# A change to a kernel

A Trainium2 kernel in Tile for eight cores. Each change is traced through the code before it is run; then its result is given, and at the end why.

## The inputs

From the reference program:

~~~python
kernel_name = 'mk_decoder_postln_d1_seqx_r8_0b9aef'
~~~

The reference program's inputs, by name, type and shape, before any split over the cores:

~~~text
x: bfloat16 [16, 256, 128]
ctx_1024: bfloat16 [16, 1601, 128]
L0_attn_Wr: bfloat16 [128, 128]
L0_attn_Wk: bfloat16 [128, 128]
L0_attn_Wv: bfloat16 [128, 128]
L0_attn_Wo: bfloat16 [128, 128]
L0_attn_decay: bfloat16 [128]
L0_attn_ln_w: bfloat16 [128]
L0_xattn_Wq: bfloat16 [128, 1024]
L0_xattn_bq: bfloat16 [1024]
L0_xattn_Wk: bfloat16 [128, 1024]
L0_xattn_bk: bfloat16 [1024]
L0_xattn_Wv: bfloat16 [128, 1024]
L0_xattn_bv: bfloat16 [1024]
L0_xattn_Wo: bfloat16 [1024, 128]
L0_xattn_bo: bfloat16 [128]
L0_ffn_Wr: bfloat16 [128, 8]
L0_ffn_W1: bfloat16 [8, 128, 512]
L0_ffn_W2: bfloat16 [8, 512, 128]
~~~

## The kernel

This version passes the check below. Parts that the changes do not touch are left out, as marked.

~~~python
import ml_dtypes
import numpy as np
from concourse import mybir
import concourse.bass as bass
AF = mybir.ActivationFunctionType
OP = mybir.AluOpType
AX = mybir.AxisListType
BF = mybir.dt.bfloat16
F32 = mybir.dt.float32
U32 = mybir.dt.uint32
I32 = mybir.dt.int32
PSUM = bass.MemoryType.PSUM
P = 128
NU = 4
NCH = 13
H = 16
E = 8
LK = 1601
GROUPS = [list(range(8))]
DEN_MIN = 1e-25
DEN_MAX = 1e25
def input_shard_spec():
    return {}
def kernel(tc, ins, outs):
    nc = tc.nc
    out = outs[0]
    ident_np = np.eye(P, dtype=np.float32)
    bf_np = np.concatenate([ident_np, np.triu(np.ones((P, P), np.float32), 1)], axis=1).astype(ml_dtypes.bfloat16)
    consts_np = np.concatenate([ident_np, np.tile(np.arange(E, dtype=np.float32)[None], (P, 1))], axis=1)
    lower_np = np.repeat((np.arange(8)[None, :] < np.arange(8)[:, None]).astype(np.float32), E, axis=1)
    bf_d = nc.inline_tensor(bf_np, name="bf_tab")
    consts_d = nc.inline_tensor(consts_np, name="consts_tab")
    lower_d = nc.inline_tensor(lower_np, name="lower_tab")
    from contextlib import ExitStack
    with ExitStack() as es:
        sb = es.enter_context(tc.tile_pool(name="sb", bufs=1))
        wk = es.enter_context(tc.tile_pool(name="wk", bufs=2))
        ep = es.enter_context(tc.tile_pool(name="ep", bufs=8))
        hp = es.enter_context(tc.tile_pool(name="hp", bufs=8))
        psS = es.enter_context(tc.tile_pool(name="psS", bufs=2, space=PSUM))
        psO = es.enter_context(tc.tile_pool(name="psO", bufs=1, space=PSUM))
        psM = es.enter_context(tc.tile_pool(name="psM", bufs=3, space=PSUM))
        cvec = sb.tile([P, 2], BF, name="cvec")
        wa = sb.tile([P, 4, P], BF, name="wa")
        bfc = sb.tile([P, 2 * P], BF, name="bfc")
        nc.sync.dma_start(out=wa[:, 2, :], in_=ins["L0_attn_Wr"][:, :])
        nc.scalar.dma_start(out=wa[:, 0, :], in_=ins["L0_attn_Wk"][:, :])
        nc.scalar.dma_start(out=wa[:, 1, :], in_=ins["L0_attn_Wv"][:, :])
        nc.scalar.dma_start(out=bfc[:], in_=bf_d[:, :])
        nc.scalar.dma_start(out=cvec[:, 0:1], in_=ins["L0_attn_decay"][:].rearrange("(p o) -> p o", o=1))
        nc.scalar.dma_start(out=cvec[:, 1:2], in_=ins["L0_attn_ln_w"][:].rearrange("(p o) -> p o", o=1))
        pid = nc.sync.partition_id()
        xs = sb.tile([P, NU, P], BF, name="xs")
        def load_x(b):
            nc.sync.dma_start(
# ... lines 56 to 77 stand in the diff
        bo = sb.tile([1, P], BF, name="bo")
        wr = sb.tile([P, E], BF, name="wr")
        consts = sb.tile([P, P + E], F32, name="consts")
        lower = sb.tile([P, 64], F32, name="lower")
        w1 = sb.tile([P, E, 512], BF, name="w1")
        w2 = sb.tile([P, E, 4, P], BF, name="w2")
# ... lines 84 to 96 stand in the diff
        nc.sync.dma_start(out=bo[:], in_=ins["L0_xattn_bo"][:].rearrange("(o p) -> o p", o=1))
        nc.sync.dma_start(out=wr[:], in_=ins["L0_ffn_Wr"][:, :])
        nc.sync.dma_start(out=consts[:], in_=consts_d[:, :])
        nc.sync.dma_start(out=lower[:], in_=lower_d[bass.ds(pid, 1), :].to_broadcast([P, 64]))
        nc.sync.dma_start(out=w1[:], in_=ins["L0_ffn_W1"][:, :, :].rearrange("e d f -> d e f"))
        nc.sync.dma_start(out=w2[:], in_=ins["L0_ffn_W2"][:, :, :].rearrange("e (p c) d -> p e c d", c=4))
        identb = bfc[:, 0:P]
        ub = bfc[:, P:2 * P]
        identf = consts[:, 0:P]
        iota8 = consts[:, P:P + E]
        warm = sb.tile([P, 1], F32, name="warm")
        nc.vector.memset(warm[:], 0.0)
        nc.scalar.activation(warm[:], warm[:], AF.Tanh)
        onesb = sb.tile([P, P], BF, name="onesb")
# ... lines 111 to 119 stand in the diff
        nc.gpsimd.memset(meanb[:], 1.0 / 128)
        mhalf = sb.tile([P, 4], F32, name="mhalf")
        nc.gpsimd.memset(mhalf[:], -0.5)
        zf = sb.tile([P, 256], F32, name="zf")
        nc.gpsimd.memset(zf[:], 0.0)
        xT = sb.tile([P, NU * P], BF, name="xT")
        def x_turn(b, eng="dve"):
            pt = psM.tile([P, 1024], BF, tag="m", name="pt")
            for k in range(2):
                nc.tensor.transpose(pt[:, k * P:(k + 1) * P], xs[:, 2 * b + k, :], identb)
            if eng == "act":
                nc.scalar.copy(xT[:, b * 256:b * 256 + 256], pt[:, 0:256])
            else:
                nc.vector.tensor_copy(xT[:, b * 256:b * 256 + 256], pt[:, 0:256])
        asum = sb.tile([P, 4], F32, name="asum")
        s4 = sb.tile([P, 4], F32, name="s4")
        hs = sb.tile([P, 4], F32, name="hs")
        wq3 = sb.tile([P, 4, P], BF, name="wq3")
        waT = sb.tile([P, 4, P], BF, name="waT")
        def tern_scale(i0, i1):
            nc.vector.tensor_reduce(out=asum[:, i0:i1], in_=wa[:, i0:i1, :], axis=AX.X, op=OP.add, apply_absolute_value=True)
            nc.vector.tensor_scalar(s4[:, i0:i1], asum[:, i0:i1], 1.0 / 128, 1e-5, OP.mult, OP.max)
            nc.vector.tensor_scalar(hs[:, i0:i1], s4[:, i0:i1], 0.5, None, OP.mult)
        def tern_scale_act(i):
            aab = wk.tile([P, P], F32, tag="aab", name="aab")
            nc.scalar.activation(aab[:], wa[:, i, :], AF.Abs, accum_out=asum[:, i:i + 1])
            nc.gpsimd.tensor_scalar(s4[:, i:i + 1], asum[:, i:i + 1], 1.0 / 128, 1e-5, OP.mult, OP.max)
            nc.gpsimd.tensor_scalar(hs[:, i:i + 1], s4[:, i:i + 1], 0.5, None, OP.mult)
        negs = {}
        def tern_neg(i, eng=None):
            negs[i] = neg = wk.tile([P, P], BF, tag=f"neg{i}", name="neg")
            (eng or nc.vector).tensor_scalar(neg[:], wa[:, i, :], -2.0, s4[:, i:i + 1], OP.mult, OP.is_gt)
        def tern_pos(i):
            neg = negs[i]
            nc.vector.scalar_tensor_tensor(wq3[:, i, :], wa[:, i, :], hs[:, i:i + 1], neg[:], OP.is_gt, OP.subtract)
        def tern_turn(i0, i1, pool=psM, tag="m"):
            pt = pool.tile([P, 1024], BF, tag=tag, name="pt")
            for i in range(i0, i1):
                nc.tensor.transpose(pt[:, i * P:(i + 1) * P], wq3[:, i, :], identb)
            return pt
        def tern_put(pt, i0, i1):
            nc.vector.tensor_copy(waT[:, i0:i1, :].rearrange("p a b -> p (a b)"), pt[:, i0 * P:i1 * P])
# ... lines 162 to 171 left out
        def decay0():
            nc.vector.tensor_scalar(dec[:], dth[:], 0.5, 0.5, OP.mult, OP.add)
            nc.vector.tensor_scalar(decc[:], dec[:], 1e-7, None, OP.max)
        def decay_scan(eng):
            eng.tensor_tensor_scan(gs[:, 1:256], decc[:].to_broadcast([P, 255]), zf[:, 1:256], 1e10, OP.mult, OP.add)
# ... lines 177 to 183 left out
        def rwkv_kv_mm(b):
            pkv = psM.tile([P, 512], F32, tag="m", name="pkv")
# ... lines 186 to 188 left out
        def rwkv_r_mm(b):
            pr = psM.tile([P, 512], F32, tag="m", name="pr")
# ... lines 191 to 206 left out
        def rwkv_scan(b):
            kv, rth, rl = rws[b]
            st = wk.tile([P, 256], F32, tag="st", name="st")
            nc.vector.tensor_tensor_scan(st[:], decc[:].to_broadcast([P, 256]), kv[:], 0.0, OP.mult, OP.add)
            rws[b] = (st, rth, rl)
        def rwkv_z(b, k):
            st, rth, rl = rws[b]
            zz = wk.tile([P, P], BF, tag="zz", name="zz")
            nc.vector.scalar_tensor_tensor(zz[:], unit_of(rth, k), 1.0, unit_of(st, k), OP.add, OP.mult)
            nc.vector.tensor_tensor(zhi[2 * b + k][:], unit_of(rl, k), unit_of(st, k), OP.mult)
            nc.vector.tensor_tensor(zsq[2 * b + k][:], zz[:], zz[:], OP.mult)
        def ln_stats(src, tag=""):
            st6 = wk.tile([P, 6], F32, tag="st6" + tag, name="st6")
            nc.vector.bn_stats(st6[:], src)
# ... lines 221 to 223 left out
            nc.vector.tensor_scalar(ve[:], mv[:, 1:2], 1e-5, None, OP.add)
# ... lines 225 to 227 left out
        def ln_apply(dst, src, stats):
            mv, rstd = stats
            for d in dst:
                nc.vector.tensor_scalar(d, src, mv[:, 0:1], rstd[:], OP.subtract, OP.mult)
        x1 = [sb.tile([P, P], F32, name=f"x1_{u}") for u in range(NU)]
        x1y = [sb.tile([P, P], F32, name=f"x1y_{u}") for u in range(NU)]
        x1T = [sb.tile([P, P], BF, name=f"x1T_{u}") for u in range(NU)]
        x1bs = {}
        aos = {}
        def attn_mm(u):
            pa = psM.tile([P, 512], F32, tag="m", name="pa")
            nc.tensor.matmul(pa[:, P:P + 1], lhsT=zsq[u][:], rhs=meanb[:], start=True, stop=False)
            nc.tensor.matmul(pa[:, 0:P], lhsT=zhi[u][:], rhs=waT[:, 3, :], start=False, stop=True)
            ms = wk.tile([P, 1], F32, tag="ms", name="ms")
            nc.vector.tensor_scalar(ms[:], pa[:, P:P + 1], 1e-6, None, OP.add)
            rr = wk.tile([P, 1], F32, tag="rr", name="rr")
            nc.gpsimd.tensor_tensor(rr[:], ms[:], mhalf[:, 0:1], OP.pow)
            t0 = wk.tile([P, P], F32, tag="t0", name="t0")
            nc.vector.tensor_tensor(t0[:], pa[:, 0:P], sobc[:], OP.mult)
            aos[u] = (t0, rr)
        def attn_sum(u):
            t0, rr = aos[u]
            t2 = wk.tile([P, P], F32, tag="t2a", name="t2")
            nc.vector.scalar_tensor_tensor(t2[:], t0[:], rr[:], xs[:, u, :], OP.mult, OP.add)
            aos[u] = (t2, ln_stats(t2[:], "a"))
        def attn_norm_b(u):
            t2, stats = aos[u]
            x1bs[u] = wk.tile([P, P], BF, tag="x1b", name="x1b")
            ln_apply([x1bs[u][:]], t2[:], stats)
        def attn_norm_f(u):
            t2, stats = aos[u]
            ln_apply([x1[u][:]], t2[:], stats)
        def attn_norm(u):
            attn_norm_b(u)
            attn_norm_f(u)
        def attn_turn(u, mid=None):
            p2 = psM.tile([P, 1024], BF, tag="m", name="p2")
            nc.tensor.transpose(p2[:, 0:P], x1bs[u][:], identb)
# ... lines 266 to 293 stand in the diff
        def make_qbias(k):
# ... lines 295 to 303 stand in the diff
                if j < 12:
                    nc.gpsimd.memset(V[b][j][:, :, 64], 1.0)
# ... lines 306 to 336 stand in the diff
            pby = psM.tile([P, 512], F32, tag="m", name="pby")
            for c in range(8):
                nc.tensor.matmul(pby[0:1, 0:P], lhsT=bqv[:, 8 + c:9 + c], rhs=wo[:, c, :], start=(c == 0), stop=False)
            nc.tensor.matmul(pby[0:1, 0:P], lhsT=onesb[0:1, 0:1], rhs=bo[:], start=False, stop=True)
            nc.vector.tensor_copy(yrow[:], pby[0:1, 0:P])
        def make_ybias():
            pby = psM.tile([P, 512], F32, tag="m", name="pby")
            nc.tensor.matmul(pby[:, 0:P], lhsT=onesf[0:1, :], rhs=yrow[:], start=True, stop=True)
            nc.vector.tensor_copy(ybias[:], pby[:, 0:P])
        def x1_bias(u):
            nc.gpsimd.tensor_tensor(x1y[u][:], x1[u][:], ybias[:], OP.add)
        den = sb.tile([P, NU, H], F32, name="den")
        x2 = [sb.tile([P, P], F32, name=f"x2_{u}") for u in range(NU)]
        oh = [sb.tile([P, E], F32, name=f"oh_{u}") for u in range(NU)]
        ohb = [sb.tile([P, E], BF, name=f"ohb_{u}") for u in range(NU)]
        ptoks = [sb.tile([P, 2], F32, name=f"ptok{b}") for b in range(2)]
        rooms = [sb.tile([P, 2], F32, name=f"room{b}") for b in range(2)]
        ptok = [ptoks[u // 2][:, u % 2:u % 2 + 1] for u in range(NU)]
        room = [rooms[u // 2][:, u % 2:u % 2 + 1] for u in range(NU)]
        lowoh = [sb.tile([P, 8, E], F32, name=f"lowoh_{u}") for u in range(NU)]
        low3 = lower[:].rearrange("p (r e) -> p r e", e=E)
        tot0 = sb.tile([P, E], F32, name="tot0")
        left0 = sb.tile([P, E], F32, name="left0")
        acc = [sb.tile([P, P], F32, name=f"acc_{u}") for u in range(NU)]
        wrf = sb.tile([P, E], F32, name="wrf")
        obs = {}
        def finish_group(u, g, po):
            if (u, g) == (NU - 1, 3):
                o4 = po[:, 0:260].rearrange("p (h d) -> p h d", d=65)
            else:
                osb = wk.tile([P, 260], F32, tag="osb", name="osb")
                nc.vector.tensor_copy(osb[:], po[:, 0:260])
                o4 = osb[:].rearrange("p (h d) -> p h d", d=65)
            rd = wk.tile([P, 4], F32, tag="rd", name="rd")
            nc.vector.reciprocal(rd[:], o4[:, :, 64])
            ob = wk.tile([P, 4, 64], BF, tag="ob", name="ob")
            nc.vector.tensor_tensor(ob[:], o4[:, :, 0:64], rd[:].unsqueeze(2).to_broadcast([P, 4, 64]), OP.mult)
# ... lines 374 to 378 left out
        def turn_group(u, g):
            ob = obs.pop((u, g))
            p4 = psM.tile([P, 1024], BF, tag="m", name="p4")
            for k in range(2):
                nc.tensor.transpose(p4[:, k * P:(k + 1) * P], ob[:, 2 * k:2 * k + 2, :].rearrange("p a b -> p (a b)"), identb)
            nc.vector.tensor_copy(OTs[u][:, 2 * g:2 * g + 2, :].rearrange("p a b -> p (a b)"), p4[:, 0:2 * P])
        qTs, OTs, xTbs = {}, {}, {}
        def qgroup(u, g):
            if g == 0:
                qTs[u] = wk.tile([P, H, P], BF, tag="qT", name="qT")
            pq = psM.tile([P, 512], F32, tag="m", name="pq")
            for k in range(4):
                nc.tensor.matmul(pq[:, k * P:(k + 1) * P], lhsT=aw[:, 4 * g + k, :], rhs=x1T[u][:], start=(k == 0), stop=(k == 3))
            nc.vector.tensor_tensor(
                qTs[u][:, 4 * g:4 * g + 4, :], pq[:].rearrange("p (a b) -> p a b", a=4),
                qbias[:, 4 * g:4 * g + 4].unsqueeze(2).to_broadcast([P, 4, P]), OP.add,
            )
        def qgroup_split():
            qTs[0] = wk.tile([P, H, P], BF, tag="qT", name="qT")
            pqs = []
            for k in range(4):
                if k % 2 == 0:
                    pqs.append(psM.tile([P, 512], F32, tag="m", name="pq"))
                nc.tensor.matmul(pqs[-1][:, (k % 2) * P:(k % 2 + 1) * P], lhsT=aw[:, k, :], rhs=x1T[0][:], start=(k % 2 == 0), stop=(k % 2 == 1))
            nc.vector.tensor_tensor(
                qTs[0][:, 0:2, :], pqs[0][:, 0:256].rearrange("p (a b) -> p a b", a=2),
                qbias[:, 0:2].unsqueeze(2).to_broadcast([P, 2, P]), OP.add,
            )
            for k in range(2):
                nc.scalar.activation(qTs[0][:, 2 + k, :], pqs[1][:, k * P:(k + 1) * P], AF.Identity, bias=qbias[:, 2 + k:3 + k])
        pos = {}
        def scores(u, i, between):
            b = u // 2
            S = psS.tile([P, 1024], F32, tag="sc", name="S")
            bus = (2 * i, 2 * i + 1)
            for k, bu in enumerate(bus):
                g, j = divmod(bu, NCH)
                nc.tensor.matmul(
                    S[:, k * 512:(k + 1) * 512], lhsT=cT[b][:, j * P:(j + 1) * P],
# ... lines 418 to 424 left out
        def av(item):
            u, Et, k, bu = item
            b = u // 2
            g, j = divmod(bu, NCH)
            if j == 0:
                pos[g] = psO.tile([P, 512], F32, tag="o", name="po")
# ... lines 431 to 433 left out
            for h in range(4):
                nc.tensor.matmul(
                    po[:, h * 65:(h + 1) * 65], lhsT=Et[:, k * 512 + h * P:k * 512 + (h + 1) * P],
                    rhs=V[b][j][:, 4 * g + h, :], start=(j == 0 and h == 0), stop=(j == NCH - 1 and h == 3),
                )
            if j == NCH - 1:
                finish_group(u, g, po)
        pst = {}
        def post_sum(u):
            py = psM.tile([P, 512], F32, tag="m", name="py")
# ... lines 444 to 446 left out
            nc.vector.tensor_tensor(t2[:], py[:, 0:P], x1y[u][:], OP.add)
# ... lines 448 to 455 left out
        def x2_turn(u, mid=None, bf_first=False):
            p5 = psM.tile([P, 512], F32, tag="m", name="p5")
# ... lines 458 to 469 left out
        def route(u, gaps=()):
# ... lines 471 to 475 left out
            p6 = psM.tile([P, 512], F32, tag="m", name="p6")
# ... lines 477 to 495 left out
        def route_p(u):
            lg, nm = rts[u]
            ex = wk.tile([P, E], F32, tag="ex", name="ex")
            se = wk.tile([P, 1], F32, tag="se", name="se")
            nc.scalar.activation(ex[:], lg[:], AF.Exp, bias=nm[:], accum_out=se[:])
            nc.vector.reciprocal(ptok[u], se[:])
        def rank(b):
            p7 = psM.tile([P, 512], F32, tag="m", name="p7")
# ... lines 504 to 507 left out
            nc.tensor.matmul(p7[:, E:2 * E], lhsT=identb, rhs=ohb[2 * b][:], start=False, stop=True)
            for k in range(2):
                u = 2 * b + k
                rk = wk.tile([P, E], F32, tag=f"rk{k}", name="rk")
                if b == 0:
                    nc.vector.tensor_scalar(rk[:], p7[:, k * E:(k + 1) * E], -1.0, 512.0, OP.mult, OP.add)
# ... lines 514 to 518 left out
        def rank_own(b):
            for k in range(2):
                u = 2 * b + k
                rj = wk.tile([P, E], F32, tag="rj", name="rj")
                nc.vector.scalar_tensor_tensor(rj[:], rks[u][:], 1.0, oh[u][:], OP.mult, OP.mult, accum_out=room[u])
# ... lines 524 to 530 left out
        def ffn_acc(u, e, pz, dst=None, first=False):
            a = (acc[u] if dst is None else dst)[:]
            if e == 0 or first:
                nc.vector.tensor_scalar(a, pz[:, 0:P], oh[u][:, e:e + 1], None, OP.mult)
            else:
                nc.vector.scalar_tensor_tensor(a, pz[:, 0:P], oh[u][:, e:e + 1], a, OP.mult, OP.add)
        def ffn_mm1(u, e, dst):
            w1e = w1[:, e, :].rearrange("p (f c) -> p c f", c=4)
            for c in range(4):
                nc.tensor.matmul(dst[:, c * P:(c + 1) * P], lhsT=w1e[:, c, :], rhs=xTbs[u][:], start=(c == 0), stop=(c == 3))
        hbs_ = {}
        def ffn1(u, e, eng="dve"):
            ph = psM.tile([P, 512], F32, tag="m", name="ph")
            ffn_mm1(u, e, ph[:])
            hb = wk.tile([P, 512], BF, tag="hb", name="hb")
            if eng == "act":
# ... lines 547 to 550 left out
        def ffn2(u, e):
            ffn_mm2(u, e, hbs_.pop((u, e)), psM, "m")
        def ffn_pair1(u, e2, engs=("act", "act")):
            ph = psS.tile([P, 1024], F32, tag="sc", name="ph")
            hbs = []
            for k in range(2):
                ffn_mm1(u, 2 * e2 + k, ph[:, k * 512:(k + 1) * 512])
            for k in range(2):
                hb = hp.tile([P, 512], BF, tag="hbt", name="hbt")
                if engs[k] == "act":
                    nc.scalar.activation(hb[:], ph[:, k * 512:(k + 1) * 512], AF.Relu)
                else:
                    nc.vector.tensor_scalar(hb[:], ph[:, k * 512:(k + 1) * 512], 0.0, None, OP.max)
                hbs.append(hb)
            return hbs
        def ffn_tail(u, first=0):
            hbs = [None] * (2 * first)
            for e2 in range(first, 4):
                ph = psS.tile([P, 1024], F32, tag="sc", name="ph")
                for k in range(2):
                    ffn_mm1(u, 2 * e2 + k, ph[:, k * 512:(k + 1) * 512])
                for k in range(2):
# ... lines 573 to 577 left out
                    hbs.append(hb)
                if e2 > first:
                    for k in range(2):
                        e = 2 * e2 - 2 + k
                        ffn_mm2(u, e, hbs[e], psM, "m")
            for e in (6, 7):
                ffn_mm2(u, e, hbs[e], psM, "m")
        allc = [sb.tile([P, 8, E + 1], F32, name=f"allc{b}") for b in range(2)]
        def counts(b):
            cnt = wk.tile([P, E + 1], F32, tag="cnt", name="cnt")
            p8 = psM.tile([P, 512], F32, tag="m", name="p8")
# ... lines 589 to 594 left out
        def check_parts(b):
            d2 = den[:, 2 * b:2 * b + 2, :].rearrange("p a b -> p (a b)")
            okh = wk.tile([P, 2 * H], F32, tag="okh", name="okh")
            okb = wk.tile([P, 2 * H], F32, tag="okb", name="okb")
            oks = wk.tile([P, 1], F32, tag="oks", name="oks")
            return [
                lambda: nc.vector.tensor_scalar(okh[:], d2, DEN_MAX, None, OP.is_le),
                lambda: nc.vector.scalar_tensor_tensor(okb[:], d2, DEN_MIN, okh[:], OP.is_ge, OP.mult, accum_out=oks[:]),
                lambda: nc.vector.tensor_scalar(bads[b][:], oks[:], -1.0, 2.0 * H, OP.mult, OP.add),
            ]
        def check_range(b):
            for part in check_parts(b):
                part()
# ... lines 608 to 614 left out
        def totals():
            nc.vector.tensor_reduce(out=tot0[:], in_=allc[0][:, :, 0:E].rearrange("p r e -> p e r"), axis=AX.X, op=OP.add)
            nc.vector.tensor_scalar(left0[:], tot0[:], -1.0, 512.0, OP.mult, OP.add)
        kps = {}
        def keep(u):
            ml = wk.tile([P, 8, E], F32, tag="ml", name="ml")
            rt = wk.tile([P, 1], F32, tag="rtk", name="rt")
            nc.vector.scalar_tensor_tensor(ml[:], allc[u // 2][:, :, 0:E], 1.0, lowoh[u][:], OP.mult, OP.mult, accum_out=rt[:])
            kps[u] = wk.tile([P, 1], F32, tag=f"kp{u}", name=f"kp{u}")
            nc.vector.tensor_scalar(kps[u][:], rt[:], room[u], ptok[u], OP.is_lt, OP.mult)
        fns = {}
        def final_sum(u, mid=None):
            t2 = wk.tile([P, P], F32, tag=f"t2f{u % 2}", name="t2")
            nc.vector.scalar_tensor_tensor(t2[:], acc[u][:], kps[u][:], x2[u][:], OP.mult, OP.add)
            if mid:
                mid()
            fns[u] = (t2, ln_stats(t2[:], f"f{u % 2}"))
        def final_norm(u):
            t2, stats = fns[u]
            ln_apply([mine[u // 2][:, u % 2, :]], t2[:], stats)
        def final(b):
            for k in range(2):
                final_sum(2 * b + k)
            for k in range(2):
                final_norm(2 * b + k)
        def gather(b):
            src = mine[b][:].rearrange("p u d -> p (u d)")
            half = (slice(0, 64), slice(64, 128))
            with tc.collective(replica_groups=GROUPS, shared_outs=[every[b][:]], sems=2) as cc:
                for h in range(2):
                    cc.remote_dma_broadcast_einops(every[b][half[h]], src[half[h]], remote_sem=cc.sems[h], repeat="R p f -> S p R f")
                for h in range(2):
                    cc.wait_inc(cc.sems[h], 16, acquire=[every[b][half[h]]])
                    nc.sync.dma_start(
                        out=out[8 * b:8 * b + 8, :, :].rearrange("r (p t) d -> p r (t d)", p=P)[half[h]],
                        in_=every[b][half[h]],
                    )
        ENG = mybir.EngineType
        def spin(n, w=512, pw=None):
            if pw is None:
# ... lines 655 to 661 stand in the diff
            decay_th()
            x_turn(0, "act")
            nc.gpsimd.tensor_tensor(skv[:], s4[:, 0:1], s4[:, 1:2], OP.mult)
            nc.gpsimd.tensor_scalar(skv[:], skv[:], 0.5, None, OP.mult)
            nc.gpsimd.tensor_copy(lnwf[:], cvec[:, 1:2])
            for i in range(3):
                tern_neg(i)
            decay0()
            tern_scale_act(3)
            tern_neg(3, nc.gpsimd)
            dg = sb.tile([P, P], F32, name="dg")
            nc.gpsimd.tensor_scalar(dg[:], identb, s4[:, 3:4], None, OP.mult)
            spin(3)
            tern_pos(0)
            tern_pos(1)
            pt01 = tern_turn(0, 2)
            tern_pos(2)
            pt2 = tern_turn(2, 3)
            tern_put(pt01, 0, 2)
            pkv = rwkv_kv_mm(0)
# ... lines 682 to 719 stand in the diff
        fills = {}
        def at(step, fn):
# ... lines 722 to 731 stand in the diff
        at(7, lambda: make_A_half(6))
        for g in range(2, 4):
            at(5 * g - 2, lambda g=g: qgroup(0, g))
        at(7, lambda: attn_mm(1))
        at(9, lambda: attn_sum(1))
        at(11, lambda: attn_norm(1))
# ... lines 738 to 745 stand in the diff
        at(27, make_ybias)
        for u in range(2):
            at(28, lambda u=u: x1_bias(u))
        at(16, lambda: x_turn(1))
        at(19, lambda: rwkv_mm(1))
        at(20, lambda: rwkv_state(1))
        at(21, lambda: rwkv_scan(1))
        at(22, lambda: rwkv_z(1, 0))
        at(24, lambda: rwkv_z(1, 1))
        for u, st in ((2, 25), (3, 28)):
            at(st, lambda u=u: attn_mm(u))
            at(st + 2, lambda u=u: attn_sum(u))
            at(st + 4, lambda u=u: attn_norm(u))
            at(st + 6, lambda u=u: attn_turn(u))
        for u in range(2, 4):
            at(36, lambda u=u: x1_bias(u))
        for u in (2, 3):
            for g in range(4):
                at(26 * u - 8 + 6 * g, lambda u=u, g=g: qgroup(u, g))
        cn0 = {}
        def after_unit(u, t):
            at(t + 6, lambda: post_sum(u))
            at(t + 8, lambda: post_norm(u))
            at(t + 10, lambda: x2_turn(u))
            at(t + 12, lambda: route(u))
            at(t + 15, lambda: route_p(u))
            for e in range(E if u < 2 else 2):
                at(t + 13 + 2 * e, lambda e=e: ffn1(u, e, "act" if e % 4 == 3 else "dve"))
                at(t + 15 + 2 * e, lambda e=e: ffn2(u, e))
            if u == 1:
                at(t + 18, lambda: rank(0))
                at(t + 19, lambda: rank_own(0))
                at(t + 18, lambda: check_range(0))
                at(t + 19, lambda: cn0.update(c=counts(0)))
                at(t + 19, lambda: send_counts(0, cn0["c"]))
                at(t + 28, totals)
                at(t + 29, lambda: keep(0))
# ... lines 783 to 792 left out
        def av_one(step):
            u, Et, k, bu = pend[0]
            av(pend.pop(0))
            g, j = divmod(bu, NCH)
            if j == NCH - 1:
# ... lines 798 to 800 left out
            return j == NCH - 1
        with tc.manual_schedule(engines={ENG.PE, ENG.Activation, ENG.DVE}):
            for step in range(26 * NU):
                todo += fills.pop(step, [])
                n = min(4, max(0, len(pend) - 2))
                ends = any(item[3] % NCH == NCH - 1 for item in pend[:n])
# ... lines 807 to 809 left out
                for _ in range(n):
                    u, _, _, bu = pend[0]
                    if (u // 2, bu % NCH, bu // NCH // 2) not in have_v:
# ... lines 813 to 824 left out
                todo += fills.pop(step, [])
                fill_one()
                step += 1
            rest = todo + [f for st in sorted(fills) for f in fills[st]]
            turn_last = rest.pop()
            for f in rest:
                f()
        with tc.manual_schedule(engines={ENG.PE, ENG.Activation, ENG.DVE}):
            h2 = ffn_pair1(2, 1)
            h2 += ffn_pair1(2, 2)
            turn_last()
            post_sum(3)
            pz = {}
            def z2(e, pool=psM, tag="m"):
                pz[e] = ffn_z(h2[e - 2], e, pool, tag)
            def acc2(e):
                ffn_acc(2, e, pz[e])
            odd = sb.tile([P, P], F32, name="odd")
            def z3(e):
                pz[e] = ffn_z(h[e], e, *((psO, "o") if e % 4 == 3 else (psM, "m")))
            def acc3(e):
                ffn_acc(3, e, pz[e], odd if e % 2 else None, e == 1)
            z2(2)
            z2(3)
            h2 += ffn_pair1(2, 3)
            z2(4, psO, "o")
            z2(5)
            acc2(2)
            acc2(3)
            post_norm(3)
            acc2(4)
            x2_turn(3, lambda: (z2(6), z2(7, psO, "o")), True)
            acc2(5)
            acc2(6)
            h = ffn_pair1(3, 0)
            checks = check_parts(1)
# ... lines 861 to 890 stand in the diff
            t2s = [wk.tile([P, P], F32, tag=f"t2f{k}", name="t2") for k in range(2)]
            def marks(k):
                ml = wk.tile([P, 8, E], F32, tag="ml", name="ml")
# ... lines 894 to 901 stand in the diff
            for k in range(2):
                nc.vector.bn_stats(st6[:, k, :], t2s[k][:])
            for k in range(2):
                nc.vector.bn_aggr(mv[:, k, :], st6[:, k, :])
            ve = wk.tile([P, 2], F32, tag="vep", name="ve")
            nc.vector.tensor_scalar(ve[:], mv[:, :, 1], 1e-5, None, OP.add)
            rstd = wk.tile([P, 2], F32, tag="rstdp", name="rstd")
            nc.gpsimd.tensor_tensor(rstd[:], ve[:], mhalf[:, 0:2], OP.pow)
            for k in range(2):
                nc.vector.tensor_scalar(mine[1][:, k, :], t2s[k][:], mv[:, k, 0:1], rstd[:, k:k + 1], OP.subtract, OP.mult)
        gather(1)
        flg = sb.tile([P, 2], F32, name="flg")
        for b in range(2):
# ... lines 915 to 920 stand in the diff
                qgroup(u, g)
            Ob = sb.tile([P, H, 64], BF, tag="Obm", name="Ob")
            with tc.For_i(0, H, 1) as h:
                qh = wk.tile([P, P], BF, tag="qh", name="qh")
                nc.vector.tensor_copy(qh[:], qTs[u][:, bass.ds(h, 1), :].rearrange("p a b -> p (a b)"))
                m2 = wk.tile([P, 2], F32, tag="m2m", name="m2")
                Ss = []
                for k in range(2):
                    S = psS.tile([P, 1024], F32, tag="sc", name="S")
                    w = 1024 if k == 0 else LK - 1024
                    for c in range(0, w, 512):
                        n = min(512, w - c)
                        nc.tensor.matmul(S[:, c:c + n], lhsT=qh[:], rhs=cT[b][:, k * 1024 + c:k * 1024 + c + n], start=True, stop=True)
                    nc.vector.tensor_reduce(out=m2[:, k:k + 1], in_=S[:, 0:w], axis=AX.X, op=OP.max)
                    Ss.append((S, w))
# ... lines 936 to 946 stand in the diff
                        nc.tensor.transpose(p3[:, (j - j0) * P:(j - j0 + 1) * P], Em[:, j * P:(j + 1) * P], identb)
                    nc.vector.tensor_copy(ET[:, j0 * P:j1 * P], p3[:, 0:(j1 - j0) * P])
                po = psO.tile([P, 512], F32, tag="o", name="po")
                for j in range(NCH):
                    vh = wk.tile([P, 65], BF, tag="vhm", name="vh")
                    nc.vector.tensor_copy(vh[:], V[b][j][:, bass.ds(h, 1), :].rearrange("p a b -> p (a b)"))
                    nc.tensor.matmul(po[:, 0:65], lhsT=ET[:, j * P:(j + 1) * P], rhs=vh[:], start=(j == 0), stop=(j == NCH - 1))
                rd = wk.tile([P, 1], F32, tag="rdm", name="rd")
                nc.vector.reciprocal(rd[:], po[:, 64:65])
                nc.vector.tensor_scalar(Ob[:, bass.ds(h, 1), :].rearrange("p a b -> p (a b)"), po[:, 0:64], rd[:], None, OP.mult)
            OTs[u] = wk.tile([P, 8, P], BF, tag="OT", name="OT")
            p4 = psM.tile([P, 1024], BF, tag="m", name="p4")
            for k in range(8):
                nc.tensor.transpose(p4[:, k * P:(k + 1) * P], Ob[:, 2 * k:2 * k + 2, :].rearrange("p a b -> p (a b)"), identb)
            nc.vector.tensor_copy(OTs[u][:].rearrange("p a b -> p (a b)"), p4[:])
        outside = nc.values_load(flgi[0:1, 0:1], min_val=0, max_val=1 << 20)
        with tc.If(outside > 0):
            for u in range(NU):
                attention_max(u)
                post(u)
                x2_turn(u)
                route(u)
                route_p(u)
                ffn_tail(u)
            for b in range(2):
                rank(b)
                rank_own(b)
                send_counts(b, counts(b))
                if b == 0:
                    totals()
                for k in range(2):
                    keep(2 * b + k)
                final(b)
                gather(b)
~~~

## The check

Each version is built for the chip and then run in the instruction-level simulator with its race detector on. The run must end, and the outputs must be finite and agree with the reference within bounds. A version can fail by a data race, a semaphore race, a deadlock, NaN or inf, wrong values, a read of memory that it has not written, or a refusal by the build. The simulator fills memory that was never written with NaN and refuses most reads of bytes that still belong to an earlier tile. Tile gives a tile its slot at its first write; tiles of one tag take their slots in the order in which the code first writes them, while other ready work may be reordered; a deadlock over slots is found when the kernel is built.

## Change 1, to the kernel above

~~~diff
--- before.py
+++ after.py
@@ -56,22 +56,22 @@
                 out=xs[:, 2 * b:2 * b + 2, :],
                 in_=ins["x"][bass.ds(pid + 8 * b, 1), :, :].rearrange("o (p u) d -> p (o u) d", p=P),
             )
-        cn = []
+        cT = [sb.tile([P, NCH * P], BF, name=f"cT{b}") for b in range(2)]
         for b in range(2):
-            t = sb.tile([P, NCH, P], BF, name=f"cn{b}")
-            nc.gpsimd.memset(t[64:128, 12, :], 0.0)
-            cn.append(t)
+            nc.gpsimd.memset(cT[b][:, LK:NCH * P], 0.0)
         def load_ctx(b):
-            nc.sync.dma_start(
-                out=cn[b][:, 0:12, :],
-                in_=ins["ctx_1024"][bass.ds(pid + 8 * b, 1), 0:1536, :].rearrange("o (p j) d -> p (o j) d", j=12),
+            nc.sync.dma_start_transpose(
+                out=cT[b][:, 0:1600].rearrange("p (o k) -> p o k", o=1),
+                in_=ins["ctx_1024"][bass.ds(pid + 8 * b, 1), 0:1600, :].rearrange("o k d -> (o k) d"),
             )
-            nc.sync.dma_start(
-                out=cn[b][0:65, 12, :],
-                in_=ins["ctx_1024"][bass.ds(pid + 8 * b, 1), 1536:1601, :].rearrange("o p d -> p (o d)"),
-            )
-        wq = sb.tile([P, 1024], BF, name="wq")
-        wkk = sb.tile([P, 1024], BF, name="wkk")
+        def load_last(b):
+            with nc.allow_non_contiguous_dma(reason="one key"):
+                nc.sync.dma_start(
+                    out=cT[b][:, 1600:1601],
+                    in_=ins["ctx_1024"][bass.ds(pid + 8 * b, 1), 1600:1601, :].rearrange("o k d -> d (o k)"),
+                )
+        wqT = sb.tile([P, 8, P], BF, name="wqT")
+        wkT = sb.tile([P, 8, P], BF, name="wkT")
         wv = sb.tile([P, 1024], BF, name="wv")
         wo = sb.tile([P, 8, P], BF, name="wo")
         bqv = sb.tile([P, 16], BF, name="bqv")
@@ -84,13 +84,15 @@
         load_x(0)
         nc.sync.dma_start(out=wa[:, 3, :], in_=ins["L0_attn_Wo"][:, :])
         load_ctx(0)
-        nc.sync.dma_start(out=wq[:], in_=ins["L0_xattn_Wq"][:, :])
-        nc.sync.dma_start(out=wkk[:], in_=ins["L0_xattn_Wk"][:, :])
         nc.sync.dma_start(out=wv[:], in_=ins["L0_xattn_Wv"][:, :])
+        nc.sync.dma_start_transpose(out=wqT[:], in_=ins["L0_xattn_Wq"][:, :])
+        nc.sync.dma_start_transpose(out=wkT[:], in_=ins["L0_xattn_Wk"][:, :])
+        load_last(0)
         with nc.allow_non_contiguous_dma(reason="bias columns"):
             nc.sync.dma_start(out=bqv[:, 0:8], in_=ins["L0_xattn_bq"][:].rearrange("(c p) -> p c", p=P))
         load_x(1)
         load_ctx(1)
+        load_last(1)
         nc.sync.dma_start(out=wo[:], in_=ins["L0_xattn_Wo"][:, :].rearrange("(c p) d -> p c d", p=P))
         with nc.allow_non_contiguous_dma(reason="bias columns"):
             nc.sync.dma_start(out=bqv[:, 8:16], in_=ins["L0_xattn_bv"][:].rearrange("(c p) -> p c", p=P))
@@ -111,9 +113,6 @@
         nc.vector.memset(onesb[:], 1.0)
         spn = sb.tile([P, 512], BF, name="spn")
         nc.vector.memset(spn[:], 0.0)
-        wkB = sb.tile([P, 8, 2, P], BF, name="wkB")
-        nc.vector.memset(wkB[0:64, :, 1, :], 0.0)
-        nc.vector.memset(wkB[64:128, :, 0, :], 0.0)
         onesf = sb.tile([P, P], F32, name="onesf")
         nc.gpsimd.memset(onesf[:], 1.0)
         meanb = sb.tile([P, 1], BF, name="meanb")
@@ -266,28 +265,13 @@
             if mid:
                 mid()
             nc.vector.tensor_copy(x1T[u][:], p2[:, 0:P])
-        wqT = sb.tile([P, 8, P], BF, name="wqT")
-        def wq_turn(k, pool=psM, tag="m"):
-            pt = pool.tile([P, 2048 if tag == "sc" else 1024], BF, tag=tag, name="pt")
-            cp = nc.scalar.copy if tag == "sc" else nc.vector.tensor_copy
-            for c in range(4):
-                nc.tensor.transpose(pt[:, c * P:(c + 1) * P], wq[:, (4 * k + c) * P:(4 * k + c + 1) * P], identb)
-            cp(wqT[:, 4 * k:4 * k + 4, :].rearrange("p a b -> p (a b)"), pt[:, 0:512])
-        def wk_turn(k, pool=psM, tag="m"):
-            pt = pool.tile([P, 2048 if tag == "sc" else 1024], BF, tag=tag, name="pt")
-            cp = nc.scalar.copy if tag == "sc" else nc.vector.tensor_copy
-            for c in range(4):
-                nc.tensor.transpose(pt[:, c * P:(c + 1) * P], wkk[:, (4 * k + c) * P:(4 * k + c + 1) * P], identb)
-            for i in range(2):
-                r = slice(64 * i, 64 * i + 64)
-                cp(wkB[r, 4 * k:4 * k + 4, i, :], pt[r, 0:512].rearrange("p (a b) -> p a b", a=4))
         aw = sb.tile([P, H, P], BF, name="aw")
         def make_A_half(c, pool=psM, tag="m"):
-            pa2 = pool.tile([P, 512 if tag == "m" else 1024], F32, tag=tag, name="pa2")
-            for k in range(2):
+            pa2 = pool.tile([P, 512], F32, tag=tag, name="pa2")
+            for k in range(4):
+                r = slice(64 * (k % 2), 64 * (k % 2) + 64)
                 nc.tensor.matmul(
-                    pa2[:, k * 256:(k + 1) * 256], lhsT=wqT[:, c + k, :],
-                    rhs=wkB[:, c + k, :, :].rearrange("p a b -> p (a b)"), start=(k == 0), stop=(k == 1),
+                    pa2[:, k * P:(k + 1) * P], lhsT=wqT[r, c + k // 2, :], rhs=wkT[r, c + k // 2, :], start=(k == 0), stop=(k == 3),
                 )
             nc.scalar.copy(aw[:, 2 * c:2 * c + 4, :].rearrange("p a b -> p (a b)"), pa2[:, 0:512])
         qbias = sb.tile([P, H], F32, name="qbias")
@@ -295,9 +279,9 @@
             pb = psM.tile([P, 512], F32, tag="m", name="pb")
             for i in range(8):
                 h = 8 * k + i
-                nc.tensor.matmul(pb[:, i:i + 1], lhsT=wkB[:, h // 2, h % 2, :], rhs=bqv[:, h // 2:h // 2 + 1], start=(i == 0), stop=(i == 7))
+                r = slice(64 * (h % 2), 64 * (h % 2) + 64)
+                nc.tensor.matmul(pb[:, i:i + 1], lhsT=wkT[r, h // 2, :], rhs=bqv[r, h // 2:h // 2 + 1], start=(i == 0), stop=(i == 7))
             nc.vector.tensor_copy(qbias[:, 8 * k:8 * k + 8], pb[:, 0:8])
-        cT = [sb.tile([P, NCH * P], BF, name=f"cT{b}") for b in range(2)]
         V = [[sb.tile([P, H, 65], BF, name=f"V{b}_{j}") for j in range(NCH)] for b in range(2)]
         for b in range(2):
             for j in range(NCH):
@@ -306,31 +290,27 @@
                 else:
                     nc.gpsimd.memset(V[b][j][:, :, 64], 0.0)
                     nc.gpsimd.memset(V[b][j][0:65, :, 64], 1.0)
-        def ctx_T(b, part, eng):
-            j0, j1 = ((0, 7), (7, 13))[part]
-            p3 = psM.tile([P, 1024], BF, tag="m", name="p3")
-            for j in range(j0, j1):
-                nc.tensor.transpose(p3[:, (j - j0) * P:(j - j0 + 1) * P], cn[b][:, j, :], identb)
-            if eng == "act":
-                nc.scalar.copy(cT[b][:, j0 * P:j1 * P], p3[:, 0:(j1 - j0) * P])
-            else:
-                nc.vector.tensor_copy(cT[b][:, j0 * P:j1 * P], p3[:, 0:(j1 - j0) * P])
-        def ctx_T_all(b):
-            p3 = psS.tile([P, 2048], BF, tag="sc", name="p3")
-            for j in range(NCH):
-                nc.tensor.transpose(p3[:, j * P:(j + 1) * P], cn[b][:, j, :], identb)
-            return p3
         have_v = set()
-        def v_half(b, j, hh, eng, pool=None, tag="m"):
+        def v_mm(b, j, hh, dst):
+            nc.tensor.matmul(dst, lhsT=cT[b][:, j * P:(j + 1) * P], rhs=wv[:, hh * 512:(hh + 1) * 512], start=True, stop=True)
+        def v_put(b, j, hh, eng, src):
             have_v.add((b, j, hh))
-            pv2 = (pool or psM).tile([P, 512], F32, tag=tag, name="pv2")
-            nc.tensor.matmul(pv2[:], lhsT=cT[b][:, j * P:(j + 1) * P], rhs=wv[:, hh * 512:(hh + 1) * 512], start=True, stop=True)
-            src = pv2[:].rearrange("p (h d) -> p h d", d=64)
+            src = src.rearrange("p (h d) -> p h d", d=64)
             dst = V[b][j][:, hh * 8:(hh + 1) * 8, 0:64]
             if eng == "act":
                 nc.scalar.copy(dst, src)
             else:
                 nc.vector.tensor_copy(dst, src)
+        def v_half(b, j, hh, eng, pool=None, tag="m"):
+            pv2 = (pool or psM).tile([P, 512], F32, tag=tag, name="pv2")
+            v_mm(b, j, hh, pv2[:])
+            v_put(b, j, hh, eng, pv2[:])
+        def v_pair(b, j, hh):
+            pv4 = psS.tile([P, 1024], F32, tag="sc", name="pv4")
+            for k in range(2):
+                v_mm(b, j + k, hh, pv4[:, k * 512:(k + 1) * 512])
+            for k in range(2):
+                v_put(b, j + k, hh, "act", pv4[:, k * 512:(k + 1) * 512])
         ybias = sb.tile([P, P], F32, name="ybias")
         yrow = sb.tile([1, P], F32, name="yrow")
         def make_yrow():
@@ -655,7 +635,7 @@
                 pw = psO.tile([P, 512], F32, tag="o", name="pw")
             for _ in range(n):
                 nc.tensor.matmul(pw[:, 0:w], lhsT=spn[:, 0:P], rhs=spn[:, 0:w], start=True, stop=True)
-        V_PRE = 5
+        V_PRE = 9
         with tc.manual_schedule(engines={ENG.PE, ENG.Activation, ENG.DVE}):
             spin(6)
             tern_scale(0, 3)
@@ -682,38 +662,30 @@
             tern_put(pt2, 2, 3)
             decay_scan(nc.vector)
             rws[0] = (pkv, *rwkv_r_mm(0))
-            p3 = [psS.tile([P, 2048], BF, tag="sc", name="p3") for _ in range(2)]
-            for j in range(NCH):
-                nc.tensor.transpose(p3[j // 8][:, (j % 8) * P:(j % 8 + 1) * P], cn[0][:, j, :], identb)
-            nc.scalar.copy(cT[0][:, 0:8 * P], p3[0][:, 0:8 * P])
-            nc.scalar.copy(cT[0][:, 8 * P:NCH * P], p3[1][:, 0:(NCH - 8) * P])
             rwkv_state(0)
             tern_pos(3)
             rwkv_scan(0)
-            spin(5)
-            wq_turn(0, psS, "sc")
+            spin(2)
+            v_pair(0, 0, 0)
+            v_pair(0, 2, 0)
             pt3 = tern_turn(3, 4)
             pso = psM.tile([P, 512], F32, tag="m", name="pso")
             nc.tensor.matmul(pso[:, 0:P], lhsT=onesf[:], rhs=dg[:], start=True, stop=True)
-            wk_turn(0, psS, "sc")
             rwkv_z(0, 0)
             tern_put(pt3, 3, 4)
             nc.vector.tensor_copy(sobc[:], pso[:, 0:P])
             attn_mm(0)
-            v_half(0, 0, 0, "act", psO, "o")
-            sp = psS.tile([P, 1024], F32, tag="sc", name="sp")
-            spin(3, 512, sp)
-            make_A_half(0, psS, "sc")
+            make_A_half(0, psO, "o")
+            v_pair(0, 4, 0)
             attn_sum(0)
             make_qbias(0)
-            v_half(0, 1, 0, "dve")
-            v_half(0, 2, 0, "act", psO, "o")
+            v_half(0, 6, 0, "dve")
+            v_pair(0, 7, 0)
             attn_norm_b(0)
-            spin(3, 512, sp)
-            attn_turn(0, lambda: v_half(0, 3, 0, "act", psO, "o"))
+            spin(3)
+            attn_turn(0, lambda: spin(1))
             qgroup_split()
-            v_half(0, 4, 0, "act", psO, "o")
-            spin(1, 512, sp)
+            spin(2)
             attn_norm_f(0)
             rwkv_z(0, 1)
             nc.vector.tensor_copy(wrf[:], wr[:])
@@ -722,10 +694,8 @@
             fills.setdefault(step, []).append(fn)
         halves = [(j, hh) for hh in range(2) for j in range(NCH)]
         for i, (j, hh) in enumerate(halves[V_PRE:]):
-            at(i * 19 // 20, lambda i=i, j=j, hh=hh: v_half(0, j, hh, "act" if i % 3 == 0 else "dve"))
-        at(1, lambda: wq_turn(1))
-        at(2, lambda: make_A_half(2))
-        at(3, lambda: wk_turn(1))
+            at(i, lambda i=i, j=j, hh=hh: v_half(0, j, hh, "act" if i % 3 == 0 else "dve"))
+        at(1, lambda: make_A_half(2))
         at(4, lambda: qgroup(0, 1))
         at(5, lambda: make_A_half(4))
         at(6, lambda: make_qbias(1))
@@ -738,8 +708,6 @@
         at(13, lambda: attn_turn(1))
         for g in range(4):
             at((20, 23, 29, 36)[g], lambda g=g: qgroup(1, g))
-        at(15, lambda: ctx_T(1, 0, "dve"))
-        at(18, lambda: ctx_T(1, 1, "dve"))
         for i, (j, hh) in enumerate(halves):
             at(22 + i * 38 // (2 * NCH), lambda i=i, j=j, hh=hh: v_half(1, j, hh, "act" if i % 3 == 0 else "dve"))
         at(25, make_yrow)
@@ -861,30 +829,28 @@
             route(3, [lambda: None] + checks)
             h += ffn_pair1(3, 1)
             z3(0)
-            z3(1)
             cn1 = counts(1)
             send_counts(1, cn1)
+            h += ffn_pair1(3, 2)
+            z3(1)
             acc2(7)
             acc3(0)
             acc3(1)
-            h += ffn_pair1(3, 2)
+            h += ffn_pair1(3, 3)
+            z3(2)
+            acc3(2)
             rank(1)
-            z3(2)
             z3(3)
-            acc3(2)
             acc3(3)
-            h += ffn_pair1(3, 3)
-            rank_own(1)
             z3(4)
             z3(5)
+            rank_own(1)
             acc3(4)
             acc3(5)
-            route_p(3)
             z3(6)
             z3(7)
             acc3(6)
-            acc3(7)
-            nc.vector.tensor_tensor(acc[3][:], acc[3][:], odd[:], OP.add)
+            route_p(3)
             rt = wk.tile([P, 2], F32, tag="rtp", name="rt")
             st6 = wk.tile([P, 2, 6], F32, tag="st6p", name="st6")
             mv = wk.tile([P, 2, 2], F32, tag="mvp", name="mv")
@@ -894,8 +860,10 @@
                 nc.vector.scalar_tensor_tensor(ml[:], allc[1][:, :, 0:E], 1.0, lowoh[2 + k][:], OP.mult, OP.mult, accum_out=rt[:, k:k + 1])
             marks(0)
             marks(1)
+            acc3(7)
             kp2 = wk.tile([P, 2], F32, tag="kp2", name="kp2")
             nc.vector.tensor_tensor(kp2[:], rt[:], rooms[1][:], OP.is_lt)
+            nc.vector.tensor_tensor(acc[3][:], acc[3][:], odd[:], OP.add)
             nc.vector.tensor_tensor(kp2[:], kp2[:], ptoks[1][:], OP.mult)
             for k in range(2):
                 nc.vector.scalar_tensor_tensor(t2s[k][:], acc[2 + k][:], kp2[:, k:k + 1], x2[2 + k][:], OP.mult, OP.add)
@@ -915,6 +883,7 @@
             nc.vector.tensor_reduce(out=flg[:, b:b + 1], in_=allc[b][:, :, E], axis=AX.X, op=OP.add)
         flgi = sb.tile([P, 1], I32, name="flgi")
         nc.vector.tensor_tensor(flgi[:], flg[:, 0:1], flg[:, 1:2], OP.add)
+        scratch = [sb.tile([P, NCH * P], BF, name=f"scratch{k}") for k in range(2)]
         def attention_max(u):
             b = u // 2
             for g in range(4):
@@ -936,11 +905,11 @@
                 nm = wk.tile([P, 1], F32, tag="nmm", name="nm")
                 nc.vector.tensor_tensor(nm[:], m2[:, 0:1], m2[:, 1:2], OP.max)
                 nc.vector.tensor_scalar(nm[:], nm[:], -0.125, None, OP.mult)
-                Em = cn[0][:].rearrange("p a b -> p (a b)")
+                Em = scratch[0]
                 nc.vector.memset(Em[:, LK:NCH * P], 0.0)
                 for k, (S, w) in enumerate(Ss):
                     nc.scalar.activation(Em[:, k * 1024:k * 1024 + w], S[:, 0:w], AF.Exp, bias=nm[:], scale=0.125)
-                ET = cn[1][:].rearrange("p a b -> p (a b)")
+                ET = scratch[1]
                 for j0, j1 in ((0, 7), (7, 13)):
                     p3 = psM.tile([P, 1024], BF, tag="m", name="p3")
                     for j in range(j0, j1):
~~~

### Trace

**Step 1. Hunks in order.**
1. `cn` goes. `cT[b]` [128, 1664] bf16 is allocated early, with columns 1601..1663 zeroed on gpsimd. `load_ctx` becomes a DMA transpose into columns 0..1599, and `load_last` fills column 1600. `wq` and `wkk` become `wqT` and `wkT`, both [128, 8, 128].
2. Load order on the sync queue: `wv`, two weight transposes, `load_last(0)`, later `load_last(1)`.
3. `wkB` and its two zero memsets go.
4. `wq_turn` and `wk_turn` go. `make_A_half` becomes four matmuls on 64-partition slices into one [128, 512] F32 tile.
5. `make_qbias` uses 64-partition slices, eight single columns of `pb`.
6. `ctx_T` and `ctx_T_all` go. `v_half` is split, and `v_pair` is added on psS.
7. `V_PRE` 5 to 9, the prologue reordered, `sp` gone.
8. Fills renumbered; the turns and `ctx_T` fills removed.
9. Tail of unit 3 reordered: `ffn_pair1`, `z3`, `rank`, `rank_own`, `route_p`, `acc3(7)`, the `odd` add.
10. `scratch[0..1]` replace `cn` in `attention_max`.

**Step 2. Is every byte of `cT` written before use, with the right key?** Columns 0..1599 come from the transpose, 1600 from `in_=ins["ctx_1024"][..., 1600:1601, :]`, and 1601..1663 from the memset. That is 1600 + 1 + 63 = 1664, with no gap or overlap. The old load put key 12p+j in block j; the new one is in natural order. V is built from the same `cT`, and softmax attention does not depend on key order. Block 12 covers keys 1536..1663, so rows 0..64 are real, and `memset(V[b][j][0:65, :, 64], 1.0)` marks exactly 65. Closed by that line.

**Step 3. Are the DMA transposes legal?** The Trainium skill's DMA page asks for HWDGE, an SBUF destination, 2-byte data, a partition dimension that is a multiple of 16, and 32-byte alignment. The issuer is sync and the dtype BF. The row counts are 1600 = 100·16 and 128. A `cT` row is 3328 bytes = 104·32. All the added transposes sit on the sync queue, hence in one stream. For weights, `out=wqT[:]` read as [p, c, d] = Wq[d, 128c+p] matches what `wq_turn` built. The 2-byte column of `load_last` is inside its non-contiguous allowance. Nothing fails here on the printed lines.

**Step 4. `make_A_half(0)`, indices.** For k = 0..3:
- k=0: r = 0..63, chunk 0, columns 0..127, start=True.
- k=1: r = 64..127, chunk 0, columns 128..255.
- k=2: r = 0..63, chunk 1, columns 256..383.
- k=3: r = 64..127, chunk 1, columns 384..511, stop=True.

Head is 2c+k, and half of the chunk is k%2, so `aw[:, 0:4]` gets heads 0..3. The contraction over 64 rows equals the old one over 128 with zeros. start=True at k=0 clears the whole bank's bits, and later columns find clear bits and overwrite. The arithmetic is right for c=0, 2, 4 and 6.

**Step 5. `make_A_half`, array and bank.** What happens physically when k=0 and k=1 run back to back? Operands start at partition 0, then 64, so the matmuls occupy row groups 0-1 and 2-3 of the array: different row tiles. Both outputs start at partition 0 and span 128 partitions, all four quadrants of one 2 KiB bank: `pa2 = pool.tile([P, 512], F32, ...)` is 2048 bytes. Nothing stands between k=0 and k=1 on PE; the loop body is one matmul.

Does queue order protect them? The TensorE page says matmuls on different row groups overlap, with starts about 4 ns apart, while an N=128 stream lasts over 50 ns. The PSUM page says different row tiles cannot access one bank at the same time and that software must synchronise them; two such writes raised `PSUM_COLLISION`. Does Tile add a wait? Its rule gives two TensorE instructions only queue order, and names row tiles into one bank as the exception: each row tile needs its own PSUM tile. Here both share `pa2`. This does not close.

In the earlier text, `wkB` was zeroed in the other half (`memset(wkB[0:64, :, 1, :], 0.0)`), so each matmul contracted over all 128 rows and occupied the full array; no two row tiles met. The diff removes exactly that.

**Step 6. `make_qbias`.** h=0 uses rows 0..63 into `pb[:, 0:1]`, h=1 rows 64..127 into `pb[:, 1:2]`, up to h=7 rows 64..127 into column 7. All are in the same bank, alternating row tiles: the same fault, with one-column writes.

Another K<128 matmul: `make_yrow` follows K=128 with K=1 at row 0, where row groups overlap, so that pair does not run side by side. It is different in kind.

**Step 7. V work.** `v_pair` at j = 0, 2, 4, `v_half` 6, and `v_pair` 7 give j = 0..8, nine halves, equal to `V_PRE = 9`. The remaining 17 go to steps 0..16: j=9 at step 0, j=12 at step 3, hh=1 j=0 at step 4, and hh=1 j=12 at step 16. Group 2 begins at bus 26, step 13, and its j=12 is bus 38, step 19. Supply is ahead. `v_pair` writes two halves of a 4 KiB psS tile, one bank each, with K=128.

**Step 8. PSUM slots.** psS 2×2 + psO 1 + psM 3 = 8 banks. `make_A_half(0, psO, "o")` is drained by its ACT copy before `spin(3)` takes "o" again. No held `sp` tile remains. No cycle appears.

**Step 9. Tail.** hp has 8 slots: six `h2` plus two of `h` fill them. Pair (3,1) reuses h2[0..1], read by z2(2) and z2(3); (3,2) reuses those of z2(4) and z2(5); (3,3) those of z2(6) and z2(7), issued inside `x2_turn`. z3(3) takes "o" after `acc2(7)`, z3(7) after `acc3(3)`. `acc3(7)` precedes the `odd` add, and that precedes the `t2s` sums. `route_p(3)` writes `ptok` before `kp2` multiplies `ptoks[1]`. This order holds.

**Step 10. `scratch`.** The memset covers 1601..1663, the activations 0..1600, and `ET` is copied in two parts before use. SBUF falls by more than it gains, so no sum is needed.

**Step 11. Weighing.** The data flow, keys, slots and tail order hold. The first fault met is at `make_A_half(0, psO, "o")`: adjacent matmuls from row tiles 0..63 and 64..127 into one PSUM bank with only queue order between them. It recurs at once in `make_qbias(0)` and lies on every schedule, because PE is in manual order. The forecast is a reported PSUM bank conflict between two TensorE writes. The chance of a pass rests on whether the checker treats row tiles as concurrent.

Verdict before the run: it fails with a data race (chance of passing: 23 in 100).

### Result

The version failed with a data race.

~~~text
concourse.bass_interp.WorkerRaceCondition: Worker process crashed during simulation: 1 (exit code 1), 2 (exit code 1), 3 (exit code 1), 4 (exit code 1), 5 (exit code 1), 6 (exit code 1), 7 (exit code 1), 8 (exit code 1)
Worker 1 raised bass_rust.PsumBankConflict: PSUM bank conflict (core 0): PE WRITE(pa2_403) and the earlier PE WRITE(pa2_403) both use PSUM bank 4, partitions 0-31, and nothing orders them: the earlier instruction is PE instruction #55 and engine PE is only synchronized with PE instructions through #48. PSUM collision: two Tensor Engine matmuls from different row tiles (stationary operands at SBUF partitions 0 and 64, tiling mode 64x128) write the same PSUM bank quadrant (partitions 0-127 and 0-127) without ordering. The PE array runs different row tiles of one tiling mode concurrently; on trn2 [cut]
Prior Instruction I-404 :  PE Matmult wait:S[DMAHW3_88]>=32 out=[dt.float32@pa2_403_set:[[512, 128], [1, 128]]] in=[dt.bfloat16@wkT_132_set:[[1024, 64], [1, 128]], dt.bfloat16@wqT_131_set:[[1024, 64], [1, 128]]] start_tensor_calc=True stop_tensor_calc=False tile_size=(64, 128) tile_position=(0, 0) ldweights=False  layer=timed_kernel
Current Instruction I-405 :  PE Matmult out=[dt.float32@pa2_403_set+128:[[512, 128], [1, 128]]] in=[dt.bfloat16@wkT_132_set+65536:[[1024, 64], [1, 128]], dt.bfloat16@wqT_131_set+65536:[[1024, 64], [1, 128]]] start_tensor_calc=False stop_tensor_calc=False tile_size=(64, 128) tile_position=(64, 0) ldweights=False  layer=timed_kernel
Prior Instruction Traceback:
File "kernel.py", line 678, in kernel
make_A_half(0, psO, "o")
File "kernel.py", line 273, in make_A_half
nc.tensor.matmul(
~~~

## Trying a fix

Step 5 found this: I-404 and I-405 are k=0 and k=1 of `make_A_half(0, psO, "o")`, stationary rows 0 and 64, both writing bank 4 through `pa2_403`. `make_qbias` repeats it, as step 6 says. The patch gives each row tile its own PSUM tile. The message is cut.

~~~diff
--- before.py
+++ after.py
@@ -268,19 +268,23 @@
         aw = sb.tile([P, H, P], BF, name="aw")
         def make_A_half(c, pool=psM, tag="m"):
-            pa2 = pool.tile([P, 512], F32, tag=tag, name="pa2")
+            pa2 = [pool.tile([P, 512], F32, tag=tag, name="pa2"), psM.tile([P, 512], F32, tag="m", name="pa2o")]
             for k in range(4):
                 r = slice(64 * (k % 2), 64 * (k % 2) + 64)
                 nc.tensor.matmul(
-                    pa2[:, k * P:(k + 1) * P], lhsT=wqT[r, c + k // 2, :], rhs=wkT[r, c + k // 2, :], start=(k == 0), stop=(k == 3),
+                    pa2[k % 2][:, (k // 2) * P:(k // 2 + 1) * P], lhsT=wqT[r, c + k // 2, :], rhs=wkT[r, c + k // 2, :], start=(k < 2), stop=(k >= 2),
                 )
-            nc.scalar.copy(aw[:, 2 * c:2 * c + 4, :].rearrange("p a b -> p (a b)"), pa2[:, 0:512])
+            aw4 = aw[:, 2 * c:2 * c + 4, :].rearrange("p (a b) d -> p a b d", b=2)
+            for i in range(2):
+                nc.scalar.copy(aw4[:, :, i, :], pa2[i][:, 0:256].rearrange("p (a d) -> p a d", a=2))
         qbias = sb.tile([P, H], F32, name="qbias")
         def make_qbias(k):
-            pb = psM.tile([P, 512], F32, tag="m", name="pb")
+            pb = [psM.tile([P, 512], F32, tag="m", name=f"pb{i}") for i in range(2)]
             for i in range(8):
                 h = 8 * k + i
                 r = slice(64 * (h % 2), 64 * (h % 2) + 64)
-                nc.tensor.matmul(pb[:, i:i + 1], lhsT=wkT[r, h // 2, :], rhs=bqv[r, h // 2:h // 2 + 1], start=(i == 0), stop=(i == 7))
-            nc.vector.tensor_copy(qbias[:, 8 * k:8 * k + 8], pb[:, 0:8])
+                nc.tensor.matmul(pb[i % 2][:, i // 2:i // 2 + 1], lhsT=wkT[r, h // 2, :], rhs=bqv[r, h // 2:h // 2 + 1], start=(i < 2), stop=(i >= 6))
+            qb2 = qbias[:, 8 * k:8 * k + 8].rearrange("p (a b) -> p a b", b=2)
+            for i in range(2):
+                nc.vector.tensor_copy(qb2[:, :, i], pb[i][:, 0:4])
         V = [[sb.tile([P, H, 65], BF, name=f"V{b}_{j}") for j in range(NCH)] for b in range(2)]
         for b in range(2):
~~~

Even and odd heads now write separate banks, and an engine copy drains each before reuse. Heads return to their places through the stride-2 views of `aw` and `qbias`. Each call takes at most two `psM` tiles, as in `qgroup_split`, and the eight-bank total stays. Remaining risks are a slot held by a left-out line and a later fault the first one hid; both look small. Chance of passing: 77 in 100.

The patched version passed the check.

The pass confirms that a PSUM tile per row tile closes the conflict, though the patched version was not run on a chip. The patch cures the fault and keeps the 64-partition slices. It gives up one more PSUM tile and one more copy per call. The `make_qbias` hunks were not tested alone: the failing run stopped before that site. No further printed place shows the slip.

## Why change 1 failed

The rule stands in the Trainium skill's PSUM page: different row tiles may not write one bank and quadrant at once, and software must order them. Before the change, the zeroed halves of `wkB` let every matmul of `make_A_half` and `make_qbias` contract over K=128, so neither had two row tiles.

The fault is real on the chip: the PSUM page measured error 1004 for such writes at four or more fp32 columns per matmul, and `make_A_half` writes 128. At one or two columns, as in `make_qbias`, it measured silently wrong sums.

The trace in hindsight. The forecast was right, and by the real cause. Step 5 decided it. The first result settles its open doubt, whether the checker treats row tiles as concurrent.

Step 6's second site, `make_qbias`, has the same fault by the code, but the failing run did not reach it. The patched version splits it by row tile as well.

The counts of steps 2, 4 and 7 recompute: 1600 + 1 + 63 = 1664, heads 0..3 for c=0, and 9 + 17 = 26 halves.

Step 9 rested partly on left-out lines (`ffn_z`). The pass of the patched version, whose tail is unchanged, bears it out as far as the check reaches.

To carry over. When a change narrows matmul contractions to partition slices that fall in different row tiles, here those starting at 0 and 64, check that matmuls from different row tiles of one tiling mode do not write the same PSUM bank and quadrant unless a wait or an explicit drain orders them; queue order on the Tensor engine does not separate them. A PSUM tile for each row tile is one way to keep them apart.
